# A change to a kernel

A Trainium2 kernel in raw Bass. Each change is traced through the code before it is run; then its result is given, and at the end why.

## The inputs

The reference program's inputs, by name, type and shape:

~~~text
x: float32 [4, 750, 128]
L0_tok_Wl: float32 [124, 128]
L0_tok_bl: float32 [124]
L0_tok_bias: float32 [128]
L0_tok_Wc: float32 [512, 128, 31]
L0_tok_bc: float32 [512]
L0_tok_W2: float32 [128, 512]
L0_tok_b2: float32 [128]
L0_attn_W_qkv: float32 [128, 192]
L0_attn_W_out: float32 [64, 128]
L0_attn_b_out: float32 [128]
L0_ffn_Wa: float32 [3, 160, 160]
L0_ffn_ba: float32 [3, 160]
L0_ffn_Ws: float32 [3, 160, 160]
L0_ffn_bs: float32 [3, 160]
L1_attn_k: float32 [8, 128, 60, 60]
L1_attn_v: float32 [8, 128, 60, 60]
L1_attn_w_qkvs: float32 [128, 128]
L1_attn_fc_w: float32 [128, 128]
L1_attn_fc_b: float32 [128]
L1_attn_gamma: float32 [128]
L1_attn_beta: float32 [128]
L1_ffn_router_w: float32 [64, 128]
L1_ffn_bias: float32 [64]
L1_ffn_shared_w_gate: float32 [2, 64, 128]
L1_ffn_shared_w_up: float32 [2, 64, 128]
L1_ffn_shared_w_down: float32 [2, 128, 64]
L1_ffn_w_gate: float32 [64, 64, 128]
L1_ffn_w_up: float32 [64, 64, 128]
L1_ffn_w_down: float32 [64, 128, 64]
~~~

## The kernel

This version passes the check below. Parts that the changes do not touch are left out, as marked.

~~~python
from contextlib import ExitStack, contextmanager
import numpy as np
import concourse.bass as bass
from concourse import mybir
F32 = mybir.dt.float32
F16 = mybir.dt.float16
ALU = mybir.AluOpType
ACT = mybir.ActivationFunctionType
AX = mybir.AxisListType.X
B, T_IN, C = 4, 750, 128
HEADS, TAPS = 4, 31
HID = 512
MC = HID // 128
T = T_IN - TAPS + 1
P = 120
R = T // P
HALF = T // 2
LEFT = (TAPS - 1) // 2
WT = 96
WIN = WT + TAPS - 1
ROW = HEADS * WIN
NW = 8
GW = 4
TP = NW * WT
KEYS = 7200
KW = 128
KT = KEYS // KW
TAIL = KEYS - KT * KW
CH = 4 * KW
NCH = KEYS // CH
TILES = KT + 1
CHUNKS = NCH + 1
MAXIMA = NCH * R + 1
E, FF, TOPK = 64, 64, 6
CAP = int(B * T * TOPK * 2.0 / E)
PAIRS = E // 2
NSEQ = PAIRS + 1
MT = 480
NMC = B * T // MT
EPS = 1e-5
SELU_SCALE = 1.0507009873554804934193349852946
SELU_ALPHA = 1.6732632423543772848170429916717
W_SCALE = 256.0
X_SCALE = 16.0
A_SCALE = 4.0
NWP = 6
EV, OD = (TAPS + 1) // 2, TAPS // 2
XP = TP // 2
WPIECE = 2 * (EV // 2) * 128
DOWN, ATTN, MIX = "down", "attn", "mix"
MIX_SPAN, ATTN_SPAN = (1, 43), (3, 48)
ATTN_STEPS = ([("stats", 0), ("norm", 0), ("transpose", 0), ("query", 0), ("value", 0), ("score", 0), ("turn", 0)]
              + [x for r in range(R - 1) for x in (("score", r + 1), ("weigh", r), ("turn", r + 1))]
              + [("weigh", R - 1), ("norm", 1), ("norm", 2), ("transpose", 1), ("query", 1)])
# ... lines 55 to 66 stand in the diff
QUARTERS = 3 * MC * 4
def side_steps(b):
    down = [(DOWN, b - 1, "h", k) for k in range(2)] if b else []
    attn = [(ATTN, b - 1, *x) for x in ATTN_STEPS] if b else []
    mix = [(MIX, b + 1, *x) for x in MIX_STEPS] if b + 1 < B else []
    steps = [(at, (MIX, 0, *x)) for at, x in WEIGHTS_AT.items()] if b == 0 else []
    for row, (first, last) in ((mix, MIX_SPAN), (down + attn, ATTN_SPAN)):
        times = [LONG.get(x[2:], 1) for x in row]
        steps += [(first + sum(times[:n]) * (last - first) // sum(times), x) for n, x in enumerate(row)]
    return sorted(steps, key=lambda x: x[0])
def layer_order(b):
    steps = side_steps(b)
    for i in range(QUARTERS):
        yield i // 12, i // 4 % 3, i % 4, [x for at, x in steps if at == i]
def shared_turns():
    turns, left, read = {}, {}, {"act_read": 0, "dve_read": 0}
    steps = [(MIX, 0, *x) for x in MIX_ALONE]
    for b in range(B + 1):
        for x in steps + [(DOWN, B - 1, "h", k) for k in range(2)] * (b == B):
            kind, at, what, k = x
            if what not in ("logits", "band", "apply", "h"):
                continue
            bank = 3
            if kind == MIX and at == 0:
                bank = ((1, 2) if what == "band" else (3, 0))[k % 2]
            reader = "act_read" if what == "band" else "dve_read"
            read[reader] += 1
            turns[x] = (len(turns) + 1, bank, left.get(bank), read[reader])
            left[bank] = (reader, read[reader])
        steps = [x for _, x in side_steps(b)] if b < B else []
    return turns
SHARED = shared_turns()
PAIR_S = {x: n + 1 for n, x in enumerate([("transpose", 0), ("value", 0)] + [("score", r) for r in range(R)]
                                         + [("transpose", 1)])}
PAIR_T = {x: n + 1 for n, x in enumerate([("query", 0)] + [x for r in range(R) for x in (("turn", r), ("weigh", r))]
                                         + [("query", 1)])}
NS, NT = len(PAIR_S), len(PAIR_T)
EIGHTS = KEYS // KW // 8
FIRST, LAST = 3, EIGHTS - 1
POST_STEPS = [("dve", "sum", 0, 1, 1), ("dve", "stats", 0, 2, 1), ("dve", "gamma", 0, 3, 2),
              ("dve", "beta", 0, 4, 3), ("dve", "add", 0, 5, 4), ("dve", "stats", 1, 6, 5), ("dve", "norm", 0, 7, 6),
              ("pe", "x", 0, 8, 7), ("act", "x", 0, 9, 9), ("pe", "x", 1, 11, 10), ("act", "x", 1, 12, 12),
              ("dve", "low", 0, 13, 13), ("pe", "logits", 0, 15, 13), ("dve", "logits", 0, 16, 15),
              ("act", "exp", 0, 17, 16), ("dve", "exp", 0, 17, 17), ("dve", "top", 0, 19, 18),
              ("dve", "choose", 0, 21, 19), ("dve", "share", 0, 48, 20), ("pe", "place", 0, 23, 20),
              ("dve", "place", 0, 23, 22), ("dve", "gates", 0, 50, 23), ("pe", "gates", 0, 51, 24),
              ("act", "gates", 0, 52, 26), ("dve", "gates", 1, 53, 27), ("pe", "gates", 1, 55, 28),
              ("act", "gates", 1, 56, 30), ("dve", "gates", 2, 56, 31)]
END_STEPS = [("dve", "stats", 0, 1), ("dve", "norm", 0, 3), ("dve", "add", 0, 4), ("dve", "stats", 1, 5),
             ("dve", "norm", 1, 6), ("pe", "x", 0, 7), ("act", "x", 0, 8), ("pe", "x", 1, 11), ("act", "x", 1, 12),
             ("pe", "query", 0, 15), ("act", "query", 0, 16), ("dve", "query", 0, 17),
             ("pe", "query", 1, 19), ("act", "query", 1, 20), ("dve", "query", 1, 21)]
END, POST = "end", "post"
def beside(b, engine=None, tile=None, pair=None):
    steps = [(0, e, t, None, (END, B - 1, what, k)) for e, what, k, t in END_STEPS]
    for n in range(B):
        last = n + 1 == B
        steps += [(n + 1, e, None if last else t, i if last else None, (POST, n, what, k))
                  for e, what, k, t, i in POST_STEPS]
    return [x for n, e, t, i, x in steps if (b is None or n == b) and e == engine
            and (tile is None or t == tile) and (pair is None or i == pair)]
USE = {x: n + 1 for n, x in enumerate(beside(None, "pe"))}
def uses(b, tile):
    return len([0 for n in range(b) for _ in beside(n, "pe")]) + len(
        [0 for n in range(tile) for _ in beside(b, "pe", n)])
class Order:
    def __init__(self, eng, sem):
        self.eng, self.sem, self.base, self.n = eng, sem, 0, 0
    def link(self, ins):
        ins.then_inc(self.sem, 1)
        self.n += 1
        self.eng.wait_ge(self.sem, self.base + self.n)
    @contextmanager
    def loop(self, first, end, per):
        before = self.base + self.n - first * per
        with self.eng.Fori(first, end) as i:
            self.base, self.n = before + i * per, 0
            yield i
            assert self.n == per, f"the body links {self.n} times, not {per}"
        self.base, self.n = before + end * per, 0
class Region:
    def __init__(self, tensor, words):
        self.tensor, self.words, self.at = tensor, words, 0
    def take(self, *shape, dtype=F32):
        n = int(np.prod(shape))
        words = n if dtype == F32 else (n + 1) // 2
        assert self.at + words <= self.words, (self.at + words, self.words)
        piece = self.tensor[:, self.at:self.at + words]
        self.at += words
        if dtype != F32:
            piece = piece.bitcast(dtype)[:, 0:n]
        if len(shape) == 2:
            piece = piece.rearrange("p (a b) -> p a b", a=shape[0])
        if len(shape) == 3:
            piece = piece.rearrange("p (a b c) -> p a b c", a=shape[0], b=shape[1])
        return piece
def tower(nc, d, out):
    ctx = ExitStack()
    with ctx:
        def sb(name, shape, dt=F32):
            return ctx.enter_context(nc.sbuf_tensor(name, shape, dt))
        def sem(name):
            return ctx.enter_context(nc.semaphore(name))
        ps = ctx.enter_context(nc.psum_tensor("ps", [128, 8, 512], F32))
        h = sb("h", [P, B * R, C])
        xres = sb("xres", [P, B * R, C])
        gates = sb("gates", [128, B * T], F16)
        ident = sb("ident", [128, 128])
        ones = sb("ones", [128, 128])
        ones16 = sb("ones16", [128, 128], F16)
        causal = sb("causal", [P, P])
        before = sb("before", [P, P], F16)
        bc_sb = sb("bc_sb", [128, MC])
        tokb = sb("tokb", [128, 1])
        w2_sb = sb("w2_sb", [128, MC, C])
        rows = sb("rows", [P, 6, C])
        rw_sb = sb("rw_sb", [128, E])
        rb_sb = sb("rb_sb", [1, E])
        g0 = sb("g0", [128, 128])
        m0 = sb("m0", [128, 128])
        g1 = sb("g1", [128, 128])
        m1 = sb("m1", [128, 128])
        zrow = sb("zrow", [1, 512], F16)
        carry = sb("carry", [P, E])
        stats = sb("stats", [P, R, 6])
        mv = sb("mv", [P, R, 2])
        rstd = sb("rstd", [P, R])
        vare = sb("vare", [P, R])
# ... lines 195 to 200 stand in the diff
        den = sb("den", [P, R])
        rden = sb("rden", [P, R])
        KSET = 14720
        region_k = Region(sb("region_k", [128, 2 * KSET]), 2 * KSET)
        wc = [[region_k.take(MC, n, 128, dtype=F16) for _ in range(2)] for n in (EV, OD, EV)]
        ys = [[[region_k.take(XP, dtype=F16) for _ in range(2)] for _ in range(3)] for _ in range(2)]
        zz_at = region_k.at
        zz = region_k.take(MC, T)
        k_hi, k_lo, v_hi, v_lo = [], [], [], []
        for n in range(2):
            region_k.at = n * KSET
            k_hi.append(region_k.take(KEYS, dtype=F16))
            k_lo.append(region_k.take(KEYS, dtype=F16))
            v_hi.append(region_k.take(TILES, C + 1, dtype=F16))
            v_lo.append(region_k.take(TILES, C + 1, dtype=F16))
        region_k.at = 0
        wg_hi, wg_lo, wu_hi, wu_lo, wd_hi, wd_lo = (region_k.take(NSEQ * 128, dtype=F16) for _ in range(6))
        sel_sb = region_k.take(PAIRS * 128, dtype=F16)
        assert region_k.at <= KSET
        region_b = Region(sb("region_b", [128, B * T]), B * T)
        q_hi = region_b.take(B, T, dtype=F16)
        q_lo = region_b.take(B, T, dtype=F16)
        region_b.at = 0
        wc_s = [region_b.take(8, 128) for _ in range(2)]
        x_hi = q_hi.rearrange("p b t -> p (b t)")
        x_lo = q_lo.rearrange("p b t -> p (b t)")
        gates32 = gates[:, :].bitcast(F32)
        taps = [gates32[0:WT, n * ROW:n * ROW + GW * HEADS * TAPS].rearrange("p (a k) -> p a k", k=TAPS) for n in range(2)]
        band = [gates32[0:WT, n * ROW:(n + 1) * ROW] for n in range(2)]
        xsum = gates32[:, 2 * ROW:2 * ROW + XP]
        region_c = Region(sb("region_c", [128, 8060]), 8060)
        wq_sb = region_c.take(128)[0:64]
        wk_sb = region_c.take(128)[0:64]
        wv_sb = region_c.take(128)[0:64]
        wo_sb = region_c.take(128)[0:64]
        w1_sb = region_c.take(128)
        fc_sb = region_c.take(128)
        region_c.at = 0
        xn = region_c.take(R, C)[0:P]
        yT = region_c.take(T)
        qg = region_c.take(T)
        v0 = region_c.take(R, C)[0:P]
        pr = region_c.take(T)[0:P]
        prT = region_c.take(T)[0:P]
        at_c = region_c.at
        region_c.at = 0
        wc_f = [region_c.take(WPIECE) for _ in range(2)]
        region_c.at = 0
        p_hi = [region_c.take(T, dtype=F16) for _ in range(2)]
        p_lo = [region_c.take(T, dtype=F16) for _ in range(2)]
        region_c.at = at_c
        even_sb = region_c.take(HALF + 1)
        z_even = region_c.take(HALF)
        z_odd = region_c.take(HALF)
        zn = region_c.take(HALF)
        bandT = [gates32[0:WIN, 2 * ROW:2 * ROW + HEADS * WT]]
        wq_sb = region_c.take(128)[0:64]
        wk_sb = region_c.take(128)[0:64]
        wv_sb = region_c.take(128)[0:64]
        wo_sb = region_c.take(128)[0:64]
        w1_sb = region_c.take(128)
        fc_sb = region_c.take(128)
        keys_at = region_c.at - 6 * 128
        ytmp = region_c.take(TP)
        xt = ytmp
        mask = region_c.take(2, TAPS)[0:WT]
        wmx = region_c.take(GW * HEADS)[0:WT]
        wsum = region_c.take(GW * HEADS)[0:WT]
        wrs = region_c.take(GW * HEADS)[0:WT]
        wl_sb = region_c.take(HEADS * TAPS)
        bl_sb = region_c.take(HEADS * TAPS)[0:WT]
        xw = [region_c.take(C)[0:WIN] for _ in range(2)]
        region_k.at = zz_at
        bandT.append(region_k.take(HEADS * WT)[0:WIN])
        band += [region_k.take(ROW)[0:WT] for _ in range(NBAND - 2)]
        xw += [region_k.take(C)[0:WIN] for _ in range(NBAND - 2)]
        assert region_k.at <= region_k.words
        region_c.at = keys_at
        kf = [region_c.take(CH) for _ in range(2)]
        vf = [region_c.take(CH) for _ in range(2)]
        kf_tail = region_c.take(TAIL)
        vf_tail = region_c.take(TAIL)
        region_c.at = keys_at
        wf = [region_c.take(NSEQ * 128 // NWP) for _ in range(2)]
        region_c.at = 2 * T
        xnT = region_c.take(T)
        probs = region_c.take(R, E + 2)[0:P]
        rep = region_c.take(R, E + 2)[0:P]
        slot = rep
        top8 = region_c.take(R, 8)[0:P]
        top6 = region_c.take(R, 8)[0:P]
        msk = region_c.take(R, E, dtype=F16)[0:P]
        gate2 = region_c.take(R, 2 * E)[0:P]
        g_tmp = region_c.take(T, dtype=F16)
        router_end = region_c.at
        shift = [region_c.take(R, P, dtype=F16)[0:P] for _ in range(2)]
        mxk = region_c.take(R, CHUNKS)[0:P]
        assert region_c.at <= keys_at
        region_c.at = 0
        ac = [region_c.take(MT) for _ in range(2)]
        out_cm = region_c.take(MT)
        assert region_c.at <= 2 * T
        region_c.at = router_end
        sg = [region_c.take(MT) for _ in range(2)]
        su = [region_c.take(MT) for _ in range(2)]
        a_hi = [region_c.take(MT, dtype=F16) for _ in range(2)]
# ... lines 307 to 314 stand in the diff
            post_full post_free klo_ready vps_ready vh_ready vl_ready mx_ps mx_free shift_ready
            st_ps p_hi_ready exp_sum lo_ready pv_done acc_ps acc_free wf_done
            shifted_logits logits_exp msk_ready gates_ready gates_hi
            gate_ps up_ps up_free silu_done a_ready a_hi_ready a_lo_ready down_done
# ... lines 319 to 324 stand in the diff
        s_vf = [sem(f"vf_in{u}") for u in range(2)]
        s_wf = [sem(f"wf_in{u}") for u in range(2)]
        s_tail = sem("tail_in")
        def bank(n, parts=128):
            return ps[0:parts, n]
        def two(n, parts=128):
            return ps[0:parts, n:n + 2, 0:HALF]
        def halves(ap):
            return ap.rearrange("p (a b) -> p a b", a=2)
        def stage_end(eng, n):
            eng.drain()
            eng.sem_inc(s["stage"], 1)
            eng.wait_ge(s["stage"], 5 * n)
        def band_taps(i):
            return bass.AP(tensor=band_dram.tensor, offset=i * ROW,
                           ap=[[NW * ROW + 1, WT], [WIN, GW * HEADS], [1, TAPS]])
        def taps_of(n):
            piece = wc_f[n % 2].rearrange("p (t c) -> p t c", c=128)
            return piece[:, 0:8], piece[:, 8:16]
        def attn_banks(b):
# ... lines 345 to 352 stand in the diff
            return SHARED[kind, b, what, k][:2]
        mix_loads = [(wl_sb, "WlT"), (mask, "mask"), (ident, "ident"), (tokb, "tok_bias")]
        const_loads = [
            (wq_sb, "WqT"), (wk_sb, "WkT"), (wv_sb, "WvT"), (wo_sb, "Wo"),
            (w1_sb, "W1"), (fc_sb, "fcT"), (bc_sb, "bc"), (w2_sb, "W2T"), (causal, "causal"),
            (before, "before"), (rw_sb, "rwT"), (rb_sb, "rb"),
        ]
        row_loads = ["b2", "bo", "fcb", "gamma", "beta"]
        MIX_IN = 16 * (len(mix_loads) + 1)
        CONST_IN = 16 * (len(const_loads) + len(row_loads))
        block = ctx.enter_context(nc.Block())
        @block.sync
        def _(sp):
            sp.dma_start(xt, d["xT"][0]).then_inc(s["x_in"], 16)
            for dst, name in mix_loads:
                sp.dma_start(dst[:], d[name]).then_inc(s["mix_in"], 16)
            sp.dma_start(bl_sb, d["bl"].partition_broadcast(WT)).then_inc(s["mix_in"], 16)
            for dst, name in const_loads:
                sp.dma_start(dst[:], d[name]).then_inc(s["const_in"], 16)
            for n, name in enumerate(row_loads):
                sp.dma_start(rows[:, n, :], d[name].partition_broadcast(P)).then_inc(s["const_in"], 16)
            for b in range(B):
                if b:
# ... lines 376 to 383 stand in the diff
                    u, _ = band_buffer(b, j)
                    sp.dma_start(band[u], band_dram[:, j]).then_inc(s_band[u], 16)
                    sp.dma_start(xw[u], d["xw"][NW * b + j]).then_inc(s_band[u], 16)
            sp.wait_ge(s["y_ready"], 3 * B)
            for b in range(B):
                if b >= 1:
                    sp.wait_ge(s["klo_ready"], 2 + CHUNKS * (b - 1) + 1)
                    sp.wait_ge(s["vps_ready"], 2 + CHUNKS * (b - 1) + 1)
                sp.dma_start(kf_tail, d["k"][b, :, KT * KW:]).then_inc(s_tail, 16)
                sp.dma_start(vf_tail, d["v"][b, :, KT * KW:]).then_inc(s_tail, 16)
                with sp.Fori(0, NCH // 2) as c2:
                    for u in range(2):
                        c = 2 * c2 + u
                        at = bass.ds(sp.snap(c2 * (2 * CH) + u * CH), CH)
                        sp.wait_ge(s["klo_ready"], 2 + CHUNKS * b + c)
                        sp.dma_start(kf[u], d["k"][b, :, at]).then_inc(s_kf[u], 16)
                        sp.wait_ge(s["vps_ready"], 2 + CHUNKS * b + c)
                        sp.dma_start(vf[u], d["v"][b, :, at]).then_inc(s_vf[u], 16)
            sp.wait_ge(s["klo_ready"], 2 + CHUNKS * B)
            sp.wait_ge(s["vps_ready"], 2 + CHUNKS * B)
            sp.wait_ge(s["acc_ps"], B - 1)
            sp.dma_start(sel_sb, d["sel"]).then_inc(s["const_in"], 16)
            for n in range(3 * NWP):
                if n >= 2:
                    sp.wait_ge(s["wf_done"], n - 1)
                sp.dma_start(wf[n % 2], d["experts"][n]).then_inc(s_wf[n % 2], 16)
            stage_end(sp, 1)
            out_t = out.rearrange("b (r p) c -> p (b r) c", p=P)
            with sp.Fori(0, NMC) as c:
                sp.wait_ge(s["fin_ready"], c + 1)
                sp.dma_start(out_t[:, bass.ds(c * (MT // P), MT // P), :], fin).then_inc(s["fin_out"], 16)
            sp.wait_ge(s["fin_out"], 16 * (NMC + 1))
        @block.gpsimd
        def _(pool):
            g = nc.gpsimd
            for name, n in (("klo_ready", 2), ("vps_ready", 2), ("vl_ready", 1), ("mx_free", 1),
                            ("up_free", 2), ("down_done", 2), ("fin_out", 16)):
                if n:
                    pool.sem_inc(s[name], n)
            g.memset(xsum, 0.0).then_inc(s["zero_ready"], 1)
            g.memset(power[:], -0.5)
            g.memset(eps[:], EPS)
            g.memset(carry[:], 0.0)
# ... lines 427 to 432 stand in the diff
            for n in range(2 * MC):
                e, o = taps_of(n)
                pool.wait_ge(s_wc[n % 2], 16 * (n // 2 + 1))
                if n >= 2:
                    pool.wait_ge(s["wc_ready"], n - 1)
                g.tensor_tensor(wc_s[n % 2], e, o, ALU.add).then_inc(s["wc_sum"], 1)
                if n + 2 < 2 * MC:
                    pool.wait_ge(s["wc_sum"], n + 1)
                    pool.wait_ge(s["wc_lo_ready"], n + 1)
                    pool.dma_start(wc_f[n % 2], d["WcT"][n + 2]).then_inc(s_wc[n % 2], 16)
            def power_of_variance(n):
                pool.wait_ge(s["var_ready"], n)
                own.link(g.tensor_tensor(vare[:], mv[:, :, 1], eps[:], ALU.add))
                g.tensor_tensor(rstd[:], vare[:], power[:], ALU.pow).then_inc(s["rstd_ready"], 1)
            def ones_columns(n):
                g.memset(v_hi[n][:, :, C:C + 1], 1.0)
                g.memset(v_lo[n][:, :, C:C + 1], 0.0)
            for n in range(3 * (B - 1)):
                power_of_variance(n + 1)
            pool.wait_ge(s["prod_full"], 3 * MC * B - 2)
            for b in range(B):
                kh, kl = k_hi[b % 2], k_lo[b % 2]
                if b == 1:
                    ones_columns(b)
                if b >= 2:
                    pool.wait_ge(s["acc_ps"], b - 1)
                pool.wait_ge(s_tail, 32 * (b + 1))
                own.link(g.tensor_copy(kh[:, KT * KW:], kf_tail))
                g.tensor_tensor(kl[:, KT * KW:], kf_tail, kh[:, KT * KW:], ALU.subtract
                                ).then_inc(s["klo_ready"], 1)
                def split(c2, u):
                    at = bass.ds(c2 * (2 * CH) + u * CH, CH)
                    pool.wait_ge(s_kf[u], 16 * ((NCH // 2) * b + c2 + 1))
                    pool.wait_ge(s["ones_ready"], 1)
                    own.link(g.tensor_copy(kh[:, at], kf[u]))
                    g.tensor_tensor(kl[:, at], kf[u], kh[:, at], ALU.subtract).then_inc(s["klo_ready"], 1)
                if b == 0:
                    for c in range(NCH):
                        split(c // 2, c % 2)
                        if c == 1:
                            power_of_variance(3 * (B - 1) + 1)
                            pool.wait_ge(s["prod_full"], 3 * MC * B)
                            ones_columns(0)
                else:
                    for c in range(4):
                        split(c // 2, c % 2)
                        if c % 2 == 0:
                            first = 3 * (B - 1) + 1 if b == 1 else 3 * B + 2 * (b - 2)
                            power_of_variance(first + c // 2 + 1)
                    with own.loop(2, NCH // 2, 2) as c2:
                        for u in range(2):
                            split(c2, u)
            for n in range(2):
                power_of_variance(3 * B + 2 * (B - 2) + n + 1)
            pool.wait_ge(s["acc_ps"], B - 1)
            for n in range(3 * NWP):
                part = slice((n % NWP) * (NSEQ * 128 // NWP), (n % NWP + 1) * (NSEQ * 128 // NWP))
                hi, lo = ((wg_hi, wg_lo), (wu_hi, wu_lo), (wd_hi, wd_lo))[n // NWP]
                pool.wait_ge(s_wf[n % 2], 16 * (n // 2 + 1))
                own.link(g.tensor_scalar(wf[n % 2], wf[n % 2], X_SCALE, None, ALU.mult))
                own.link(g.tensor_copy(hi[:, part], wf[n % 2]))
                g.tensor_tensor(lo[:, part], wf[n % 2], hi[:, part], ALU.subtract).then_inc(s["wf_done"], 1)
            stage_end(pool, 1)
            def low_part(n, u):
                pool.wait_ge(s["a_hi_ready"], n + 1)
                g.tensor_tensor(a_lo[u], ac[u], a_hi[u], ALU.subtract).then_inc(s["a_lo_ready"], 1)
            for n in range(NSEQ):
                low_part(n, n % 2)
                for k in range(2):
                    if (POST, B - 1, "stats", k) in beside(B, "dve", pair=n):
                        power_of_variance(3 * B + 2 * (B - 1) + k + 1)
            with pool.Fori(1, NMC) as c:
                low_part(NSEQ * c, 0)
                with pool.Fori(0, PAIRS // 2) as i:
                    low_part(NSEQ * c + 2 * i + 1, 1)
                    low_part(NSEQ * c + 2 * i + 2, 0)
# ... lines 509 to 520 stand in the diff
                    a.activation(taps[k], taps[k], ACT.Exp).then_inc(s["exp_done"], 1)
# ... lines 522 to 528 stand in the diff
                    a.activation(bandT[k % 2 * (b == 0)], bank(bk, WIN)[:, 0:HEADS * WT], ACT.Copy
                                 ).then_inc(s["act_read"], 1)
                elif what == "split":
                    act.wait_ge(s["ysum_ready"], b + 1)
                    y = ytmp.rearrange("p (n two) -> p n two", two=2)
                    for n, src in enumerate((y[:, :, 0], y[:, :, 1], xsum)):
                        a.activation(ys[b % 2][n][0], src, ACT.Copy).then_inc(s["y_hi_done"], 1)
                elif what == "high":
                    e, o = taps_of(k)
                    at = 8 * (k % 2)
                    act.wait_ge(s_wc[k % 2], 16 * (k // 2 + 1))
                    a.activation(wc[0][0][:, k // 2, at:at + 8], e, ACT.Copy, scale=W_SCALE)
                    n = 8 - k % 2
                    a.activation(wc[1][0][:, k // 2, at:at + n], o[:, 0:n], ACT.Copy, scale=W_SCALE
                                 ).then_inc(s["wc_hi_ready"], 1)
                elif what == "sums":
                    act.wait_ge(s["wc_sum"], k + 1)
                    a.activation(wc[2][0][:, k // 2, 8 * (k % 2):8 * (k % 2) + 8], wc_s[k % 2], ACT.Copy, scale=W_SCALE
                                 ).then_inc(s["wc_sum_hi"], 1)
            def attn(b, what, k):
                bk = attn_banks(b)
                if (what, k) in PAIR_S and what != "value":
                    if what == "score":
                        act.wait_ge(s["nmax_ready"], R * b + k + 1)
                        n1 = min(k + 1, 3) * P
                        last = a.activation(pr[:, 0:n1], bank(bk, P)[:, 0:n1], ACT.Exp, bias=nm[:, k:k + 1],
                                            accum_out=sums[:, k, 0:1])
                        if k >= 3:
                            last = a.activation(pr[:, HALF:(k + 1) * P], bank(bk + 1, P)[:, 0:(k - 2) * P],
                                                ACT.Exp, bias=nm[:, k:k + 1], accum_out=sums[:, k, 1:2])
                    else:
                        act.wait_ge(s["s_full"], NS * b + PAIR_S[what, k])
                        last = a.activation(halves(yT), two(bk), ACT.Copy)
                    last.then_inc(s["s_free"], 1)
                elif (what, k) == ("query", 0):
                    act.wait_ge(s["t_full"], NT * b + PAIR_T[what, k])
                    a.activation(halves(qg), two(bk + 2), ACT.Copy).then_inc(s["t_free"], 1)
                elif (what, k) == ("query", 1):
                    act.wait_ge(s["t_full"], NT * b + PAIR_T[what, k])
                    a.activation(halves(q_hi[:, b, :]), two(bk + 2), ACT.Copy).then_inc(s["q_hi_done"], 1)
                elif what == "turn":
                    act.wait_ge(s["t_full"], NT * b + PAIR_T[what, k])
                    last = a.activation(prT[:, 0:min(k + 1, 3) * P], bank(bk + 2, P)[:, 0:min(k + 1, 3) * P], ACT.Copy)
                    if k >= 3:
                        last = a.activation(prT[:, HALF:(k + 1) * P], bank(bk + 3, P)[:, 0:(k - 2) * P], ACT.Copy)
                    last.then_inc(s["t_free"], 1)
            def product_done(b, m, p):
                if p:
                    act.wait_ge(s["zneg_ready"], 2 * (MC * b + m) + p)
                    a.activation(zn, zn, ACT.Exp).then_inc(s["zexp_done"], 1)
            for what, k in MIX_ALONE:
                mix(0, what, k)
            act.wait_ge(s["wprod_ps"], 1)
            for n, (dst, scale) in enumerate(((g0, 64 ** -0.5), (m0, 1.0), (g1, C ** -0.5), (m1, 1.0))):
                last = a.activation(dst[:], bank(6)[:, 128 * n:128 * (n + 1)], ACT.Copy, scale=scale)
            last.then_inc(s["wprod_sb"], 1)
            for b in range(B):
                for m, p, quarter, steps in layer_order(b):
                    if quarter == 3:
                        product_done(b, m, p)
                    for kind, at, what, k in steps:
                        if kind == MIX:
                            mix(at, what, k)
                        if kind == ATTN:
                            attn(at, what, k)
            def exponentials(b, t, u, parts=KW):
                act.wait_ge(s["st_ps"], TILES * b + t + 1)
                if not isinstance(t, int) or t > 1:
                    act.wait_ge(s["pv_done"], TILES * b + t - 1)
                elif b:
                    act.wait_ge(s["pv_done"], TILES * b)
                st = two(2 * u, parts)
                a.activation(halves(p_hi[u][0:parts]), st, ACT.Exp).then_inc(s["p_hi_ready"], 1)
                a.activation(st, st, ACT.Exp).then_inc(s["exp_sum"], 1)
            def values_high(b, c, parts=KW):
                n = CHUNKS * b + 1 + c
# ... lines 605 to 608 left out
                else:
                    act.wait_ge(s["ones_ready"], 1)
# ... lines 611 to 614 left out
            def end(b, what, k):
                half = slice(k * HALF, (k + 1) * HALF)
                act.wait_ge(s["post_full"], USE[END, b, what, k])
                if what == "x":
                    a.activation(xnT[:, half], bank(5)[:, 0:HALF], ACT.Copy).then_inc(s["post_free"], 1)
                else:
                    a.activation(q_hi[:, b, half], bank(5)[:, 0:HALF], ACT.Copy).then_inc(s["q_hi_done"], 1)
            def post(b, what, k):
                bk = post_bank(b)
                half = slice(k * HALF, (k + 1) * HALF)
                if what == "x":
                    act.wait_ge(s["post_full"], USE[POST, b, what, k])
                    a.activation(xnT[:, half], bank(bk)[:, 0:HALF], ACT.Copy)
                    a.activation(q_hi[:, b, half], bank(bk)[:, 0:HALF], ACT.Copy).then_inc(s["post_free"], 1)
                elif what == "exp":
                    act.wait_ge(s["shifted_logits"], b + 1)
                    a.activation(probs[:, :, 0:E], probs[:, :, 0:E], ACT.Exp).then_inc(s["logits_exp"], 1)
                elif what == "gates":
                    act.wait_ge(s["post_full"], USE[POST, b, what, k])
                    a.activation(gates[0:E, b * T + k * HALF:b * T + (k + 1) * HALF], bank(bk, E)[:, 0:HALF], ACT.Copy)
                    a.activation(g_tmp[E:128, half], ps[E:128, bk, 0:HALF], ACT.Copy).then_inc(s["gates_hi"], 1)
# ... lines 636 to 694 left out
        def _(dve):
            v = nc.vector
            own = Order(dve, s["dve_own"])
            dve.wait_ge(s["mix_in"], MIX_IN)
            def mix(b, what, k):
                if what == "logits":
                    turn, bk = shared(b, what, k)
                    dve.wait_ge(s["shared_full"], turn)
                    n = GW * HEADS * TAPS
                    own.link(v.tensor_tensor(taps[k].rearrange("p (j h) k -> p j (h k)", j=GW),
                                             bank(bk, WT)[:, 0:n].rearrange("p (j n) -> p j n", j=GW),
                                             bl_sb.unsqueeze(1).broadcast_to((WT, GW, HEADS * TAPS)), ALU.add))
                    dve.sem_inc(s["dve_read"], 1)
                    edge = taps[k][:, 0:HEADS] if k == 0 else taps[k][:, (GW - 1) * HEADS:]
                    own.link(v.tensor_tensor(edge, edge, mask[:, k:k + 1, :].broadcast_to((WT, HEADS, TAPS)),
                                             ALU.add))
                    own.link(v.tensor_reduce(wmx, taps[k], AX, ALU.max))
                    v.tensor_tensor(taps[k], taps[k], wmx.unsqueeze(2).broadcast_to((WT, GW * HEADS, TAPS)),
                                    ALU.subtract).then_inc(s["shifted"], 1)
                    dve.wait_ge(s["shifted"], 2 * b + k + 1)
                elif what == "taps":
                    dve.wait_ge(s["exp_done"], 2 * b + k + 1)
                    own.link(v.tensor_reduce(wsum, taps[k], AX, ALU.add))
                    own.link(v.reciprocal(wrs, wsum))
                    v.tensor_tensor(taps[k], taps[k], wrs.unsqueeze(2).broadcast_to((WT, GW * HEADS, TAPS)),
                                    ALU.mult).then_inc(s["w_ready"], 1)
                elif what == "apply":
# ... lines 722 to 729 left out
                elif what == "split":
# ... lines 731 to 734 left out
                    dve.sem_inc(s["ysum_ready"], 1)
                    for n, src in enumerate((y[:, :, 0], y[:, :, 1], xsum)):
                        dve.wait_ge(s["y_hi_done"], 3 * b + n + 1)
                        v.tensor_tensor(ys[b % 2][n][1], src, ys[b % 2][n][0], ALU.subtract
                                        ).then_inc(s["y_ready"], 1)
                elif what == "low":
# ... lines 741 to 750 left out
                elif what == "sums":
# ... lines 752 to 758 left out
            def selu(b, m, odd, z):
                n = 2 * (MC * b + m) + odd
# ... lines 761 to 769 left out
            def product_done(b, m, p):
                dve.wait_ge(s["prod_full"], 3 * (MC * b + m) + p + 1)
# ... lines 772 to 811 left out
            def attn(b, what, k):
# ... lines 813 to 834 left out
                elif what == "weigh":
                    own.link(v.tensor_reduce(den[:, k:k + 1], sums[:, k, 0:1 + k // 3], AX, ALU.add))
# ... lines 837 to 854 left out
            for what, k in MIX_ALONE:
                mix(0, what, k)
            dve.wait_ge(s["const_in"], CONST_IN)
# ... lines 858 to 902 left out
            def end(b, what, k):
# ... lines 904 to 914 left out
                else:
                    half = slice(k * HALF, (k + 1) * HALF)
                    dve.wait_ge(s["q_hi_done"], b + k + 1)
                    own.link(v.tensor_tensor(q_lo[:, b, half], bank(5)[:, 0:HALF], q_hi[:, b, half], ALU.subtract))
                    dve.sem_inc(s["post_free"], 1)
                    dve.sem_inc(s["q_done"], 1)
            def post(b, what, k):
# ... lines 922 to 944 left out
                elif what == "low":
                    dve.wait_ge(s["post_free"], USE[POST, b, "x", 1])
                    own.link(v.tensor_tensor(q_lo[:, b, :], xnT, q_hi[:, b, :], ALU.subtract))
                elif what == "logits":
                    dve.wait_ge(s["post_full"], USE[POST, b, what, k])
                    logits = bank(bk, P)[:, 0:R * E].rearrange("p (r e) -> p r e", e=E)
                    own.link(v.tensor_reduce(den[:], logits, AX, ALU.max))
                    own.link(v.tensor_tensor(probs[:, :, 0:E], logits, den[:].unsqueeze(2).broadcast_to((P, R, E)),
# ... lines 953 to 996 left out
                elif what == "gates":
                    half = slice((k - 1) * HALF, k * HALF)
                    dve.wait_ge(s["gates_hi"], 2 * b + k)
                    own.link(v.tensor_tensor(gates[E:128, b * T + (k - 1) * HALF:b * T + k * HALF],
                                             ps[E:128, bk, 0:HALF], g_tmp[E:128, half], ALU.subtract))
# ... lines 1002 to 1045 left out
            def product(n, u, m):
                dve.wait_ge(s["silu_done"], n + 1)
                dve.wait_ge(s["up_ps"], n + 1)
                v.scalar_tensor_tensor(out=su[u], in0=sg[u], scalar=A_SCALE / X_SCALE ** 2,
                                       in1=bank(3 * u + 1)[:, 0:MT], op0=ALU.mult, op1=ALU.mult
                                       ).then_inc(s["su_ready"], 1)
                dve.wait_ge(s["su_ready"], m)
# ... lines 1053 to 1083 left out
        def _(pe):
            mm = nc.tensor.matmul
            def mix(b, what, k):
# ... lines 1087 to 1089 left out
                if what == "logits":
                    pe.wait_ge(s["x_in"], 16 * (b + 1))
                elif what == "band":
                    u, n = band_buffer(b, k)
                    pe.wait_ge(s_band[u], 32 * n)
                elif what == "apply":
                    pe.wait_ge(s["act_read"], SHARED[MIX, b, "band", k][3])
                if left:
                    pe.wait_ge(s[left[0]], left[1])
                if what == "logits":
                    for j in range(GW):
                        o = bank(bk, WT)[:, j * HEADS * TAPS:(j + 1) * HEADS * TAPS]
                        last = mm(o, xt[:, (GW * k + j) * WT:(GW * k + j + 1) * WT], wl_sb, start=True, stop=True)
                elif what == "band":
                    for g in range(HEADS):
                        last = nc.tensor.transpose(bank(bk, WIN)[:, g * WT:(g + 1) * WT],
                                                   band[u][:, g * WIN:(g + 1) * WIN], ident[0:WT, 0:WT])
# ... lines 1107 to 1109 left out
            def down(b, k):
                pe.wait_ge(s["z_ready"], 2 * MC * (b + 1))
                _, bk, left, _ = SHARED[DOWN, b, "h", k]
                pe.wait_ge(s[left[0]], left[1])
                for r in range(3):
                    t = (3 * k + r) * P
                    for m in range(MC):
                        last = mm(bank(bk, P)[:, r * C:(r + 1) * C], zz[:, m, t:t + P], w2_sb[:, m, :],
                                  start=(m == 0), stop=(m == MC - 1))
# ... lines 1119 to 1164 left out
            def conv(b, m, p, quarter):
                n = (EV, OD, EV)[p]
                if quarter == 0:
                    turn = 3 * (MC * b + m) + p
                    if turn >= 3:
                        pe.wait_ge(s["prod_free"], turn - 2)
                    if m == 0:
                        pe.wait_ge(s["y_ready"], 3 * b + p + 1)
# ... lines 1173 to 1186 left out
            pe.wait_ge(s["mix_in"], MIX_IN)
            pe.wait_ge(s["ones_ready"], 1)
            for what, k in MIX_ALONE:
                mix(0, what, k)
                if (what, k) == ("logits", 1):
                    pe.wait_ge(s["const_in"], CONST_IN)
# ... lines 1193 to 1195 left out
                    mm(bank(6)[:, 384:512], w1_sb, fc_sb, start=True, stop=True).then_inc(s["wprod_ps"], 1)
            pe.wait_ge(s["wprod_sb"], 1)
# ... lines 1198 to 1209 left out
            def end(b, what, k):
                half = slice(k * HALF, (k + 1) * HALF)
# ... lines 1212 to 1219 left out
                else:
                    last = mm(bank(5)[:, 0:HALF], g1[:], xnT[:, half], start=True, stop=True)
                last.then_inc(s["post_full"], 1)
            def post(b, what, k):
# ... lines 1224 to 1232 left out
                elif what == "logits":
                    for r in range(R):
                        o = bank(bk, P)[:, r * E:(r + 1) * E]
                        mm(o, xnT[:, r * P:(r + 1) * P], rw_sb[:], start=True, stop=False)
                        last = mm(o, ones[0:1, 0:P], rb_sb[:], start=False, stop=True)
# ... lines 1238 to 1296 left out
            def weigh(b, t, u, parts=KW):
# ... lines 1298 to 1300 left out
                def sums(r):
# ... lines 1302 to 1304 left out
                for r in range(R):
                    ph = p_hi[u][0:parts, r * P:(r + 1) * P]
                    mm(sums(r), ph, vh, start=False, stop=False, skip_group_check=True)
                    mm(sums(r), ph, vl, start=False, stop=False, skip_group_check=True)
                pe.wait_ge(s["lo_ready"], TILES * b + t + 1)
                for r in range(R):
                    last = mm(sums(r), p_lo[u][0:parts, r * P:(r + 1) * P], vh, start=False, stop=False,
# ... lines 1312 to 1432 left out
def _pieces(w):
    w = w.reshape(MC, 128, C, TAPS).transpose(0, 2, 3, 1)
    out = np.zeros((2 * MC, C, WPIECE // 128, 128), w.dtype)
    for n in range(2 * MC):
# ... lines 1437 to 1439 left out
    return out.reshape(2 * MC, C, WPIECE)
def _laid_out(i):
# ... lines 1442 to 1445 left out
    half = GW * WT
    d = {
        "xT": f([xp[b, LEFT:LEFT + TP].T for b in range(B)]),
        "xw": f([xp[b, WT * j:WT * j + WIN] for b in range(B) for j in range(NW)]),
# ... lines 1450 to 1453 left out
        "bc": f(np.asarray(i["L0_tok_bc"]).reshape(MC, 128).T),
        "W2T": f(np.asarray(i["L0_tok_W2"]).T.reshape(MC, 128, C).transpose(1, 0, 2)),
# ... lines 1456 to 1480 left out
    t = (half * np.arange(2)[None, :, None, None] + WT * np.arange(GW)[None, None, :, None]
         + np.arange(WT)[:, None, None, None])
    at = t + np.arange(TAPS) - LEFT
    m = np.where((at >= 0) & (at < T_IN), 0.0, -3e38).astype(np.float32)
    d["mask"] = f(np.stack([m[:, 0, 0], m[:, 1, GW - 1]], axis=1))
    d["ident"] = np.eye(128, dtype=np.float32)
    d["causal"] = np.triu(np.full((P, P), -1e30, np.float32), 1)
    d["before"] = np.triu(np.ones((P, P), np.float16), 1)
# ... lines 1489 to 1502 left out
~~~

## The check

Each version is built for the chip and then run in the instruction-level simulator with its race detector on. The run must end, and the outputs must be finite and agree with the reference within bounds. A version can fail by a data race, a semaphore race, a deadlock, NaN or inf, wrong values, a read of memory that it has not written, or a refusal by the build. The simulator fills memory that was never written with NaN and refuses most reads of bytes that still belong to an earlier tile.

## Change 1, to the kernel above

~~~diff
--- before.py
+++ after.py
@@ -55,12 +55,11 @@
 LAST_ATTN_STEPS = ATTN_STEPS[1:-4]
 MIX_STEPS = ([("logits", 0), ("logits", 1), ("taps", 0), ("taps", 1)]
              + [x for j in range(NW) for x in (("band", j), ("apply", j))] + [("split", 0)])
-MIX_ALONE = ([("logits", 0), ("logits", 1), ("taps", 0), ("taps", 1), ("high", 0), ("low", 0), ("high", 1),
+MIX_ALONE = ([("logits", 0), ("taps", 0), ("logits", 1), ("taps", 1), ("high", 0), ("low", 0), ("high", 1),
               ("low", 1), ("sums", 0), ("sums", 1), ("band", 0)]
-             + [x for j in range(NW - 1) for x in (("band", j + 1), ("apply", j)) + {
-                 1: (("high", 2), ("low", 2)), 3: (("sums", 2), ("high", 3), ("low", 3)), 5: (("sums", 3),)}.get(j, ())]
+             + [x for j in range(NW - 1) for x in (("band", j + 1), ("apply", j))]
              + [("apply", NW - 1), ("split", 0)])
-WEIGHTS_AT = {12 * (m - 2) + at: (what, 2 * m + half) for m in range(2, MC)
+WEIGHTS_AT = {12 * (m - 1) + at: (what, 2 * m + half) for m in range(1, MC)
               for half in range(2) for at, what in ((4 * half, "high"), (4 * half + 1, "low"), (4 * half + 3, "sums"))}
 LONG = {("taps", 1): 4, ("norm", 0): 2, ("norm", 1): 3, ("norm", 2): 3}
 NBAND = 6
@@ -195,6 +194,7 @@
         power = sb("power", [P, R])
         eps = sb("eps", [P, R])
         idle = sb("idle", [P, 1])
+        warm = sb("warm", [128, 1])
         mx2 = sb("mx2", [P, 2])
         nm = sb("nm", [P, R])
         sums = sb("sums", [P, R, 2])
@@ -307,8 +307,8 @@
         a_lo = [region_c.take(MT, dtype=F16) for _ in range(2)]
         fin = region_c.take(MT // P, C)[0:P]
         band_dram = nc.dram_tensor("band_dram", [WT, NW, HEADS * WIN], F32).ap()
-        names = """mix_in const_in ones_ready su_ready dve_own pool_own wprod_ps wprod_sb zero_ready zero_out
-            x_in shifted exp_done w_ready band_written ysum_ready y_hi_done y_ready
+        names = """mix_in const_in ones_ready warm_done su_ready dve_own pool_own wprod_ps wprod_sb zero_ready zero_out
+            x_in shifted exp_done w_ready ysum_ready y_hi_done y_ready
             shared_full act_read dve_read wc_hi_ready wc_lo_ready wc_sum wc_sum_hi wc_ready
             prod_full prod_free zneg_ready zexp_done z_ready
             s_full s_free t_full t_free nmax_ready xn_ready var_ready rstd_ready q_hi_done q_done
@@ -319,6 +319,7 @@
             out_cm_ready out_ps fin_ready fin_out
             stage""".split()
         s = {n: sem(n) for n in names}
+        s_written = [sem(f"band_written{u}") for u in range(2)]
         s_wc = [sem(f"wc_in{u}") for u in range(2)]
         s_band = [sem(f"band_in{u}") for u in range(NBAND)]
         s_kf = [sem(f"kf_in{u}") for u in range(2)]
@@ -345,8 +346,8 @@
             return 4 if b + 1 < B else 0
         def band_buffer(b, j):
             if b == 0:
-                return j % NBAND, j // NBAND + 1
-            return j % 2, (NW - 1 - j % 2) // NBAND + 1 + NW // 2 * (b - 1) + j // 2 + 1
+                return (j + 2) % NBAND, j // NBAND + 1
+            return j % 2, 1 + NW // 2 * (b - 1) + j // 2 + 1
         def post_bank(b):
             return 5 if b + 1 < B else 7
         def shared(b, what, k, kind=MIX):
@@ -376,8 +377,9 @@
                     sp.wait_ge(s["y_ready"], 3 * b)
                     sp.dma_start(xt, d["xT"][b]).then_inc(s["x_in"], 16)
                 for j in range(NW):
-                    if j == 0:
-                        sp.wait_ge(s["band_written"], 32 * (b + 1))
+                    for k in range(2):
+                        if j == (GW * k if b == 0 else 0):
+                            sp.wait_ge(s_written[k], 16 * (b + 1))
                     depth = 2 if b else NBAND
                     if j >= depth:
                         sp.wait_ge(s["shared_full"], shared(b, "apply", j - depth)[0])
@@ -427,6 +429,7 @@
             g.memset(ones16[:], 1.0)
             g.memset(zrow[:], 0.0)
             g.memset(ones[:], 1.0).then_inc(s["ones_ready"], 1)
+            pool.wait_ge(s["zero_out"], 32)
             for n in range(2):
                 pool.dma_start(wc_f[n], d["WcT"][n]).then_inc(s_wc[n], 16)
             own = Order(pool, s["pool_own"])
@@ -509,12 +512,14 @@
         @block.scalar
         def _(act):
             a = nc.scalar
+            act.wait_ge(s["ones_ready"], 1)
+            a.activation(warm[:], ones[:, 0:1], ACT.Exp).then_inc(s["warm_done"], 1)
+            act.wait_ge(s["mix_in"], MIX_IN)
             act.wait_ge(s["zero_ready"], 1)
             for n in range(2):
                 act.dma_start(band_dram.rearrange("p i (a n) -> p i a n", a=2)[:, :, n],
                               xsum[0:WT, 0:ROW // 2].unsqueeze(1).broadcast_to((WT, NW, ROW // 2))
                               ).then_inc(s["zero_out"], 16)
-            act.wait_ge(s["mix_in"], MIX_IN)
             def mix(b, what, k):
                 if what == "logits":
                     act.wait_ge(s["shifted"], 2 * b + k + 1)
@@ -522,7 +527,7 @@
                 elif what == "taps":
                     act.wait_ge(s["zero_out"], 32)
                     act.wait_ge(s["w_ready"], 2 * b + k + 1)
-                    act.dma_start(band_taps(GW * k), taps[k]).then_inc(s["band_written"], 16)
+                    act.dma_start(band_taps(GW * k), taps[k]).then_inc(s_written[k], 16)
                 elif what == "band":
                     turn, bk = shared(b, what, k)
                     act.wait_ge(s["shared_full"], turn)
~~~

### Trace

1. The hunks, in the diff's order.
 - `MIX_ALONE`: `("taps", 0)` moves ahead of `("logits", 1)`, and high/low/sums for pieces 2 and 3 leave.
 - `WEIGHTS_AT`: m now runs 1 to 3 at base 12*(m-1).
 - New SBUF tile `warm` [128,1].
 - Names: `warm_done` in, `band_written` out, list `s_written` of two semaphores in.
 - `band_buffer`: b=0 maps j to (j+2)%6, and later batches use base count 1.
 - sync: waits on `s_written[k]`, at j=0 and j=4 for b=0.
 - gpsimd: `wait_ge(s["zero_out"], 32)` before the first `wc_f` loads.
 - scalar: a warm Exp, the `mix_in` wait moved ahead of the zero DMAs, and the taps DMA now increments `s_written[k]`.

2. Can the new `MIX_ALONE` order deadlock? DVE logits 0 waits `shared_full` and raises `shifted` to 1. ACT does exp and raises `exp_done` to 1. DVE taps 0 needs `exp_done` 1 and raises `w_ready` to 1. ACT taps 0 needs `zero_out` 32 and `w_ready` 1, then issues the DMA. DVE logits 1 raises `shifted` to 2, and ACT logits 1 waits for 2. DVE taps 1 needs `exp_done` 2. Every wait names something earlier in the same sequence, and PE logits 1 needs only `x_in`. No cycle exists.

3. Do the shared scratch tiles survive that order? `wmx` is rewritten in logits 1, and its reader, the subtract of logits 0, was awaited by `dve.wait_ge(s["shifted"], 2 * b + k + 1)`. `wrs` is read by the taps 0 multiply. Its next writer is the reciprocal of taps 1, behind several linked DVE instructions and behind `exp_done` 2. ACT reaches `exp_done` 2 only after its `w_ready` 1 wait, which is that multiply's completion. That closes `wrs` by semaphore.

4. `shared_turns` keeps only logits, band, apply and h. Their order among themselves is still logits 0, logits 1, band 0, band 1, apply 0 and so on. Turns, banks and the `dve_read`/`act_read` counts stay as they were.

5. Buffers for b=0: j=0..7 give u = 2,3,4,5,0,1,2,3. The load count `j // NBAND + 1` is 1 for j=0..5 and 2 for j=6,7. Actual loads: u=2 gets j=0 then j=6, u=3 gets j=1 then j=7, and the others get one each. PE waits of 32*n match.
 For b=1, j=0: u=0, count 1+0+0+1 = 2, and u=0 had one load. For b=1, j=7: u=1, count 1+0+3+1 = 5, that is one plus four. For b=3, j=6: 1+8+3+1 = 13 = 1+12. All agree.

6. Does an early load overwrite taps? `taps[0]` is gates32 words 0..495 and `band[0]` is 0..503; `taps[1]` and `band[1]` share from 504. Loads j=0..3 go to `band[2..5]`, which lie in `region_k` at `zz_at`. j=4 writes `band[0]` and j=5 writes `band[1]`. Before j=4 sync has waited on `s_written[0]` >= 16 (at j=0) and `s_written[1]` >= 16, so both DMA reads of taps have finished. The wait at j=4 is what closes this.

7. Is `band_dram` complete for j=0..3 after only the first taps DMA? `band_taps(0)` covers 16 groups of WIN=126 words, 2016 = 4*ROW, so j=0..3 of each row. The shift of one word per partition keeps the taps in their window: 95+31 = 126. `band_taps(4)` starts at word 2016 and touches only j=4..7. Reads of j=0..3 are therefore disjoint from the second DMA, though interleaved by row. Zeros precede both DMAs through ACT's `zero_out` 32 wait.

8. Reuse of `band[2]` and `band[3]`: j=6 waits `shared_full` of apply 0, and j=7 of apply 1. PE transposed band j before apply j, and the Trainium skill's PSUM page says matmuls start and complete in program order. So band and `xw` are free. These two now hold j=6,7 in memory that aliases `zz`. DVE writes `zz` only in the layer, after split has consumed apply 7. The DVE apply lines are left out, but y cannot reach `ytmp` without reading apply's bank. `bandT[1]` is used as before.

9. For b=1, do DVE writes to `taps[0]` meet the reads of `band[0]` (j=4, b=0)? DVE has passed apply 4..7 and split, and PE issued the band transposes earlier. This is closed. Batch 1 loads at j=0 wait for both `s_written` at 32. Each semaphore has a single DMA per batch, and batch 1's taps need the `xt` load that sync issues after its batch 0 waits, so no later increment can stand in for an earlier one.

10. Start-up: ACT waits `ones_ready` 1, raised by gpsimd before its new wait. It then waits `mix_in`, raised by sync DMAs without conditions, and `zero_ready`, raised by the first memset. It issues two DMAs, 32 in all. gpsimd's `zero_out` wait is then met. Nobody on that path needs `wc_f` first, since high 0 comes after taps 1 on ACT. No deadlock.
 Does the later zero DMA collide with a rewrite of `xsum`? `bandT[0]` starts at 2*ROW, the same words. ACT writes it in band 0, after its own `zero_out` 32 wait in taps. DVE's split comes later still. Good.

11. `warm`: ACT reads `ones[:, 0:1]` after `ones_ready` and writes a private column; SBUF to SBUF Exp is legal, and `warm_done` simply has no waiter. Printed tiles sum near 203 KB against about 213 KB usable, so four bytes do not matter. Semaphores grow by two.

12. Weights: keys are 0,1,3,4,5,7 plus 12 and 24, with no collision. Piece order stays 2..7 on ACT, DVE and gpsimd, so `wc_hi_ready`, `wc_sum` and `wc_ready` count alike. gpsimd for n=2 needs `wc_ready` 1, given by sums 0. Its DMA of piece n+2 waits `wc_sum` and `wc_lo_ready` n+1. Nothing circular.
 m=1 pieces finish at i=7 and conv m=1 begins at i=12; m=3 finishes at 31 before 36. DVE at i=3 awaits product 0, which needs only m=0 weights.

13. Does a longer life of `wc_f` or `wc_s` overlap anything? `wc_f` is `region_c` 0..4095; `even_sb` starts at 4416. `xn`, `yT`, `qg` and `v0` are attention tiles, first used in layer 1. `wc_s` aliases `q_hi`/`q_lo`, written in layer 1 too. All weight steps end at i=31 of layer 0.

14. Does PE wait for m=1 weights? Formerly pieces 2 and 3 preceded `y_ready`, so a wait limited to m>=2 would have sufficed. The conv lines that would show it are left out. m=2 and 3 were already made in the layer, so some `wc` wait exists there; its range is unseen, and no printed line shows a fault.

15. Weighing: no printed line leads to a failure. The riskiest new access is the load of j=4 into `band[0]` over `taps[0]`, closed by the `s_written[k]` waits at j=0 and j=4. The remaining doubt is the unseen weight wait of conv m=1, which would show as a race. The forecast is a pass.

Verdict before the run: it passes the check (chance of passing: 86 in 100).

### Result

The version passed the check. It also gave the right result on a Trainium2 chip.

## Why change 1 passed

A near version failed with a data race:

~~~text
RaceCondition: Single-core race (core 0)
WRITE(gates) without proper synchronization with prior op READ(gates) which is DVE instruction #12, but this WRITE is only synchronized with DVE instructions through #7. The current op is SDMA packets on HWDGE queue of SP (qSPDynamicHW) engines 0,1,2,3,4,5,6,7,8,9,10,11,12,13,14,15 (#25 on engine 0).
Prior Instruction I-2759 : DVE TensorReduce wait:S[exp_done]>=2 out=[dt.float32@region_c_set+7471:[[8060, 96], [1, 16]]] in=[dt.float32@gates_set+504:[[1440, 96], [31, 16], [1, 31]]] op=AluOpType.add axis=AxisListType.X  update:S[dve_own]++1
[cut]
~~~

From that version to this one:

~~~diff
--- before.py
+++ after.py
@@ -347,6 +347,6 @@
         def band_buffer(b, j):
             if b == 0:
-                return j % NBAND, j // NBAND + 1
-            return j % 2, (NW - 1 - j % 2) // NBAND + 1 + NW // 2 * (b - 1) + j // 2 + 1
+                return (j + 2) % NBAND, j // NBAND + 1
+            return j % 2, 1 + NW // 2 * (b - 1) + j // 2 + 1
         def post_bank(b):
             return 5 if b + 1 < B else 7
@@ -378,6 +378,7 @@
                     sp.dma_start(xt, d["xT"][b]).then_inc(s["x_in"], 16)
                 for j in range(NW):
-                    if j % GW == 0:
-                        sp.wait_ge(s_written[j // GW], 16 * (b + 1))
+                    for k in range(2):
+                        if j == (GW * k if b == 0 else 0):
+                            sp.wait_ge(s_written[k], 16 * (b + 1))
                     depth = 2 if b else NBAND
                     if j >= depth:
~~~

The easiest place to break was `taps[1]`. It shares its first words with `band[1]`, both at offset 504 of `gates32`, and sync now starts loading bands after the first taps DMA alone.

In the near version `return j % NBAND, j // NBAND + 1` sent j=1 into `band[1]`. Its wait `if j % GW == 0:` covered only `s_written[0]` by then. The message matches. I-2759 is the taps 1 `tensor_reduce`, `wait:S[exp_done]>=2`, reading `gates_set+504`. DVE instructions count 4 for logits 0, 3 for taps 0 and 4 for logits 1, so this is #12, and #7 is the taps 0 multiply that `s_written[0]` covers. The writing DMA is likely j=1.

Here `(j + 2) % NBAND` puts j=0..3 in `band[2]` to `band[5]`. `band[0]` and `band[1]` are filled at j=4 and j=5, after `s_written[1]` reaches 16. Later batches still put j=1 in `band[1]`, so `if j == (GW * k if b == 0 else 0)` takes both waits at j=0; leaving that half out was not run separately. The deciding rule, that a load must be ordered after the last reader of its bytes, comes from the message; the overlap comes from the code.

The trace in hindsight. The forecast was right. Step 6 decided it: it found the alias of `taps[1]` and `band[1]`, placed j=4 in `band[0]` and j=5 in `band[1]`, and had both `s_written` waits before them. Step 9 added that later batches take both waits at j=0. Recounted and correct: the loads and waits of step 5 (5 for b=1, j=7; 13 for b=3, j=6), 2016 = 4*504 in step 7, 203256 bytes in step 11, and offsets 4096 and 4416 in step 13. Step 8 leaned on left-out DVE apply lines. Step 14 rested on unseen conv lines and a guess about the old wait's range; the pass settles that doubt for the simulated run, while the chip run shows only a right result.

To carry over. When one wait for several DMAs is split so that loads may start after the first, list which buffer each early load fills and check that no alias of it is still read by work that only the later semaphore covers, in the first batch and in later ones.
